# A change to a kernel

A Trainium2 kernel in raw Bass for eight cores. Each change is traced through the code before it is run; then its result is given, and at the end why.

## The inputs

The reference program's inputs, by name, type and shape, before any split over the cores:

~~~text
L0_attn_x: float32 [1, 2048, 128]
L0_attn_theta_log: float32 [64]
L0_attn_nu_log: float32 [64]
L0_attn_gamma_log: float32 [64]
L0_attn_B_re: float32 [64, 128]
L0_attn_B_im: float32 [64, 128]
L0_attn_C_re: float32 [128, 64]
L0_attn_C_im: float32 [128, 64]
L0_attn_D: float32 [128]
L0_ffn_W_qkv: float32 [128, 384]
L0_ffn_b_qkv: float32 [384]
L0_ffn_W_gate: float32 [128, 8]
L0_ffn_b_gate: float32 [8]
L0_ffn_W_experts: float32 [8, 128, 128]
L0_ffn_b_experts: float32 [8, 128]
L1_attn_w_qkv: float32 [128, 3072]
L1_attn_w_out: float32 [1024, 128]
L1_ffn_W1: float32 [128, 512]
L1_ffn_b1: float32 [512]
L1_ffn_W2: float32 [512, 128]
L1_ffn_b2: float32 [128]
~~~

## The kernel

This version passes the check below. Parts that the changes do not touch are left out, as marked.

~~~python
from contextlib import ExitStack
import numpy as np
import concourse.bass as bass
import concourse.mybir as mybir
FP32 = mybir.dt.float32
BF16 = mybir.dt.bfloat16
I32 = mybir.dt.int32
ALU = mybir.AluOpType
ACT = mybir.ActivationFunctionType
AX = mybir.AxisListType
NCORES = 8
P = 128
S, D = 2048, 128
HALF = 16
GLOB = 64
OWN = (S - GLOB) // NCORES
WIN = HALF + OWN
NQ = GLOB + WIN
REST = S - WIN
NCOL = S + GLOB
CH = 512
NC = S // CH
# ... lines 23 to 27 left out
NE = 8
H0, HD0 = 16, 8
NP0 = H0 // 2
# ... lines 31 to 35 left out
BLOCKS = 2
BG = GLOB // NCORES // BLOCKS
BQ = OWN // BLOCKS
# ... lines 39 to 41 left out
GQ = GLOB + HALF
assert BG + BQ == P
TILES = [slice(0, P)] + [slice(GQ + BQ * b - BG, GQ + BQ * (b + 1)) for b in range(BLOCKS)]
QT = len(TILES)
NQP = QT * P
NEG = -1.0e30
BIG = 3.0e38
# ... lines 49 to 60 stand in the diff
KPS = 2
SPP = NT // KPS
NSTEP = NP0 * SPP
UNITS = [(kc, t) for kc in range(NC) for t in range(5)]
NU = len(UNITS)
SCANS = [(half, t) for half in range(NC // 2) for t in range(5)]
NSCAN = len(SCANS)
SCAN_RING = 4
# ... lines 69 to 78 stand in the diff
    EXTRA.setdefault(_s, []).append(_job)
def lay_out_jobs():
    groups = []
    for p in range(1, NP0):
        for kc in range(NC):
# ... lines 84 to 90 stand in the diff
        jobs.append(("scan", 0, n))
        if n == TURN_LAG:
            jobs.append(("turn_left", 0, 0))
    def next_group():
# ... lines 95 to 117 stand in the diff
JOBS, PRE, BESIDE = lay_out_jobs()
FIRST_SCAN = [job[0] for job in JOBS].index("scan")
LAST_SCAN = max(j for j, job in enumerate(JOBS) if job[0] == "scan")
SCALAR_KINDS = ("u",)
# ... lines 122 to 125 left out
def drains(j):
    return sum(drained_by(i) == drained_by(j) for i in range(j + 1))
# ... lines 128 to 130 left out
def job_index(kind, p, at=0):
    return JOBS.index((kind, p, at))
def build(nc):
    def dram(name, shape, dt=FP32, kind="ExternalInput"):
        return nc.dram_tensor(name, shape, dt, kind=kind).ap()
# ... lines 136 to 147 left out
    be_in = dram("be_in", [NE, D])
    wqkv1_in = dram("wqkv1_in", [D, 3 * H1 * HD1])
    wout_in = dram("wout_in", [H1 * HD1, D])
    W1_in = dram("W1_in", [D, NI * P])
    b1_in = dram("b1_in", [P, NI])
    W2_in = dram("W2_in", [NI * P, D])
    b2_in = dram("b2_in", [D])
# ... lines 155 to 161 stand in the diff
            return ctx.enter_context(nc.sbuf_tensor(name, shape, dt))
        def sem(name):
            return ctx.enter_context(nc.semaphore(name))
        x_res = sb("x_res", [P, QT, D])
        ident = sb("ident", [P, P])
        xqT = sb("xqT", [P, NQ])
        gate_sb = sb("gate_sb", [P, QT, D])
# ... lines 169 to 189 left out
        kop = cut(NP0 * S // 2).bitcast(BF16).rearrange("p (a n) -> p a n", a=NP0)
# ... lines 191 to 205 left out
        xT = sb("xT", [P, NCOL])
        partsK = sb("partsK", [P, 3, S], BF16)
        partsQ = sb("partsQ", [P, 3, NQ], BF16)
        qleft = sb("qleft", [P, 3, H0, NLEFT], BF16)
        blocks = sb("blocks", [P, H0], BF16)
        qop = sb("qop", [P, NP0, NQ], BF16)
        qneg = sb("qneg", [P, LEFT], BF16)
        NPROBS, NPT = 4, 3
# ... lines 214 to 221 stand in the diff
        w_in = sb("w_in", [P, NCOL])
        state = w_in
        NSLOT = 5
        p1 = rot_x[:, 0:NSLOT * 2 * KW].rearrange("p (s g n) -> p s g n", s=NSLOT, g=2)
        st_cos = sb("st_cos", [P, NQ])
        st_sin = sb("st_sin", [P, NQ])
        outT0 = sb("outT0", [P, 2, NQ])
# ... lines 229 to 232 left out
        prm = sb("prm", [P, 3])
# ... lines 234 to 244 left out
        wg_sb = sb("wg_sb", [P, NE])
        bg_all = sb("bg_all", [P, NE])
        we_sb = sb("we_sb", [P, NE, D])
        be_sb = sb("be_sb", [NE + 1, D])
        logits = sb("logits", [P, QT, NE])
        gmax = sb("gmax", [P, QT])
        gsum = sb("gsum", [P, QT])
        gates = sb("gates", [P, QT, NE])
# ... lines 253 to 255 left out
        combT = sb("combT", [NE + 1, NQP])
# ... lines 257 to 264 left out
        left_rows = sb("left_rows", [2, P], BF16)
# ... lines 266 to 269 left out
        ps = ctx.enter_context(nc.psum_tensor("ps", [P, 8, CH], FP32))
# ... lines 271 to 273 left out
        def ring(j):
            return ps[:, ring_bank(j), :]
        SCAN_BANKS = 3
        def scan_bank(n):
            return ps[:, n % SCAN_BANKS, :]
        consts_made = sem("consts_made")
        ident_made = sem("ident_made")
        av_zeroed = sem("av_zeroed")
        vst_ones = sem("vst_ones")
        rows_zeroed = sem("rows_zeroed")
# ... lines 284 to 289 stand in the diff
        x_loaded = [sem(f"x_loaded{g}") for g in range(NC)]
        xres_loaded = sem("xres_loaded")
        prm_loaded = sem("prm_loaded")
        w0_loaded = sem("w0_loaded")
        gw_loaded = sem("gw_loaded")
# ... lines 295 to 307 left out
        filled = sem("filled")
        act_drained = sem("act_drained")
        dve_drained = sem("dve_drained")
        xq_made = sem("xq_made")
        hi_done = sem("hi_done")
        mid_done = sem("mid_done")
        lo_done = sem("lo_done")
        qleft_made = sem("qleft_made")
        q_stored = sem("q_stored")
        q_loaded = sem("q_loaded")
        ones_loaded = sem("ones_loaded")
        k_loaded = [sem(f"k_loaded{p}") for p in range(NP0)]
        k_half_loaded = sem("k_half_loaded")
        left_loaded = sem("left_loaded")
        gate_steps = sem("gate_steps")
        gate_max = sem("gate_max")
        gexp_in = sem("gexp_in")
        gexp_done = sem("gexp_done")
# ... lines 326 to 333 left out
        ring_filled = sem("ring_filled")
        ring_drained = sem("ring_drained")
        scan_filled = sem("scan_filled")
        scan_copied = sem("scan_copied")
# ... lines 338 to 344 left out
        gate0_steps = sem("gate0_steps")
        stats1_done = sem("stats1_done")
        std1_done = sem("std1_done")
        rstd1_done = sem("rstd1_done")
# ... lines 349 to 359 stand in the diff
            nth[kind, c] = (n, seen[eng], b)
        drained = {"act": act_drained, "dve": dve_drained}
        def bank(kind, c):
            return ps[:, nth[kind, c][2], :]
        def before(n):
            same = [m for m in range(n) if pre[m][2] == pre[n][2]]
            return pre[same[-1]] if same else None
        XG = [list(range(0, 5))] + [list(range(4 * g + 1, 4 * g + 5)) for g in range(1, NC)]
        LEVELS = S.bit_length() - 1
        EARLY = (NP0 - 1) * 2 * HD0
# ... lines 370 to 380 stand in the diff
        def part_of(m, a):
            return partsQ[:, a, :] if m == 0 else partsK[:, 2 - a, CH * (m - 1):CH * m]
        def flat(a):
            return a[:, :, :].rearrange("p t d -> p (t d)")
        def layer0_sync(sp):
            for g in range(NC):
                sp.dma_start(x_sb[:, 4 * g + 1:4 * g + 5, :],
                             x_in[CH * g:CH * (g + 1), :].rearrange("(t p) d -> p t d", p=P))\
                  .then_inc(x_loaded[g], 16)
                if g == 0:
# ... lines 391 to 425 stand in the diff
            sp.wait_ge(filled, nth["xT", NC - 1][0] + 1)
            sp.dma_start(decay, keep_in.rearrange("(a n) -> a n", a=1).broadcast_to([P, NCOL])).then_inc(keep_loaded, 16)
            sp.dma_start(we_sb[:, :, :], we_in.rearrange("e d f -> d e f")).then_inc(moe_loaded, 16)
            sp.dma_start(be_sb[0:NE, :], be_in).then_inc(moe_loaded, 16)
            sp.dma_start(be_sb[NE:NE + 1, :], bv_in).then_inc(moe_loaded, 16)
            sp.dma_start(x_res[0:GLOB, 0, :], x_in[S:NCOL, :]).then_inc(xres_loaded, 16)
            for t, tokens in enumerate(TILES):
                first = max(tokens.start, GLOB)
# ... lines 434 to 439 left out
            sp.dma_start(b2_all[:, :], b2_in.rearrange("(a n) -> a n", a=1).broadcast_to([P, D])).then_inc(l1_loaded, 16)
# ... lines 441 to 445 left out
        def layer0_gpsimd(pool):
            pool.memset(ones[:, :], 1.0).then_inc(consts_made, 1)
# ... lines 448 to 454 left out
            pool.affine_select(out=lower[:, :, :], in_=lower[:, :, :], compare_op=ALU.is_gt, fill=0.0,
                               base=0, pattern=[[1, NE], [-1, NE]], channel_multiplier=0).then_inc(consts_made, 1)
            pool.affine_select(out=blocks[:, :], in_=blocks[:, :], compare_op=ALU.is_ge, fill=0.0,
                               base=0, pattern=[[-HD0, H0]], channel_multiplier=1).then_inc(consts_made, 1)
# ... lines 459 to 539 left out
        def layer0_scalar(act):
# ... lines 541 to 563 left out
            def high(m):
                kind, c, n = ("q", 0, NQ) if m == 0 else ("k", m - 1, CH)
                act.wait_ge(filled, nth[kind, c][0] + 1)
                act.activation(part_of(m, 0), bank(kind, c)[:, 0:n], ACT.Identity,
                               bias=bqk_col[:, min(m, 1):min(m, 1) + 1]).then_inc(hi_done, 1)
            def middle(m):
                n = NQ if m == 0 else CH
                act.wait_ge(dve_drained, nth["q", 0][1] if m == 0 else nth["k", m - 1][1])
                act.activation(part_of(m, 1), rest[:, m % 3, 0:n], ACT.Copy).then_inc(mid_done, 1)
# ... lines 573 to 584 left out
            def drain_u(j):
                c = JOBS[j][1]
                n = GLOB if c < 0 else CH
                act.wait_ge(ring_filled, j + 1)
                act.activation(rot_x[:, cols_of(c)], ring(j)[:, 0:n], ACT.Identity, scale=eprm[:, 2:3])\
                   .then_inc(ring_copied, 1)
            def copy_rows(j):
                p = JOBS[j][1]
                act.wait_ge(ring_filled, j + 1)
                act.activation(qop[64:64 + SHIFT, p, 0:LEFT], ring(j)[64:64 + SHIFT, 0:LEFT], ACT.Copy)\
                   .then_inc(rows_copied, 1)
            def drain_v(c):
                drain("v", c, vst[:, TPC * c:TPC * (c + 1), :, 0:HD0],
                      bank("v", c).rearrange("p (t h d) -> p t h d", h=H0, d=HD0))
# ... lines 599 to 613 stand in the diff
                if n >= SCAN_RING:
                    act.wait_ge(ring_drained, drains(scans[n - SCAN_RING]))
# ... lines 616 to 626 stand in the diff
                if p >= 2:
                    act.wait_ge(ring_filled, job_index("out", p - 2) + 1)
                act.activation(outT0[:, p % 2, 0:NQ], av_ps, ACT.Copy).then_inc(out_drained, 1)
            for s in range(NSTEP):
                if 0 <= s - DECAY_AT < NC + 1:
                    act.wait_ge(keep_loaded, 16)
                    cols = cols_of(s - DECAY_AT if s - DECAY_AT < NC else -1)
                    act.activation(decay[:, cols], decay[:, cols], ACT.Identity, scale=r_col[:, 0:1]).then_inc(decay_done, 1)
                p, kk = s // SPP, s % SPP
                if kk == 1 and p > 0:
                    drain_out(p - 1)
                for e in (2 * s, 2 * s + 1):
                    act.wait_ge(scores_ready, e + 1)
# ... lines 640 to 652 stand in the diff
            act.wait_ge(z_sum, 3)
            act.activation(ez[:, :, EARLY:D], attn_sb[:, :, EARLY:D], ACT.Exp, scale=-1.0).then_inc(z_exp, 1)
            act.wait_ge(stats1_done, 2 * QT + 1)
            act.activation(std[:, 0:QT], var_eps[:, 0:QT], ACT.Sqrt).then_inc(std1_done, 1)
        def layer0_tensor(pe):
            def fill_pre(n):
                kind, c, b, eng = pre[n]
                prev = before(n)
                if prev:
                    pe.wait_ge(drained[prev[3]], nth[prev[0], prev[1]][1])
# ... lines 663 to 670 left out
                elif kind == "q":
                    pe.wait_ge(w0_loaded, 2 * 16)
                    pe.wait_ge(act_drained, nth["xT", 0][1])
                    pe.matmul(to[:, 0:GLOB], w0_sb[:, 0, :], xT[:, S:NCOL], start=True, stop=True)
                    mm = pe.matmul(to[:, GLOB:NQ], w0_sb[:, 0, :], xT[:, 0:WIN], start=True, stop=True)
                elif kind == "k":
                    pe.wait_ge(act_drained, nth["xT", c][1])
                    mm = pe.matmul(to, w0_sb[:, 1, :], xT[:, cols_of(c)], start=True, stop=True)
                elif kind == "logits":
                    pe.wait_ge(gw_loaded, 2 * 16)
                    pe.wait_ge(xq_made, 2)
# ... lines 682 to 684 left out
                elif kind == "v":
                    for t in range(TPC):
                        mm = pe.matmul(to[:, P * t:P * (t + 1)], xT[:, CH * c + P * t:CH * c + P * (t + 1)],
                                       w0_sb[:, 2, :], start=True, stop=True)
                else:
                    assert False
                mm.then_inc(filled, 1)
            def max_scores(to, p, kc, t, queries=None, start=True, stop=True):
                keys = slice(CH * kc, CH * (kc + 1))
# ... lines 694 to 704 stand in the diff
                last = same_bank_before(j)
                if last is None:
                    return
                if drained_by(last) == "act":
                    pe.wait_ge(ring_copied, drains(last))
                else:
# ... lines 711 to 719 stand in the diff
                    if at < 2:
                        pe.wait_ge(dve_drained, nth["k", 2 * at][1])
                    if at == 0:
                        pe.wait_ge(qleft_made, 3)
                    pe.wait_ge(lo_done, at + 2)
                    for r in range(NPROD):
# ... lines 726 to 750 stand in the diff
                    pe.wait_ge(ident_made, 1)
                    for a in range(3):
                        cols = slice(A0 + P * a, A0 + P * (a + 1)) if a < 2 else slice(0, GLOB)
                        for first in (True, False):
                            for g in range(2):
                                rows, t = (slice(0, P), 2 * a + g) if a < 2 else (slice(GLOB * g, GLOB * (g + 1)), 4)
                                left = neg_max[rows, p, t:t + 1].broadcast_to([rows.stop - rows.start, SHIFT]) if first \
# ... lines 758 to 760 left out
                elif kind == "turn_left":
                    pe.wait_ge(joined, 2)
                    pe.wait_ge(ident_made, 1)
                    pe.matmul(ring(j)[0:2, 0:P], neg_left[:, 0:1].broadcast_to([P, 2]), ident[:, :], start=True, stop=False)
                    mm = pe.matmul(ring(j)[0:2, 0:P], left_hi[:, :], ident_bf[:, :], start=False, stop=True)
                elif kind == "out":
                    pe.wait_ge(out_drained, p + 1)
                    for t in range(QT):
                        mm = pe.matmul(ring(j)[:, GLOB * t:GLOB * (t + 1)], outT0[:, p % 2, TILES[t]], fold[:, :],
                                       start=True, stop=True)
                elif kind == "u":
# ... lines 772 to 777 stand in the diff
                        mm = pe.transpose(ring(j)[0:NE, P * t:P * (t + 1)], gates[:, t, :], ident[:, :])
                elif kind == "bias":
                    pe.wait_ge(moe_loaded, 3 * 16)
                    pe.wait_ge(ring_drained, drains(job_index("combT", 0)))
                    for t in range(QT):
                        mm = pe.matmul(ring(j)[:, P * t:P * (t + 1)], combT[:, P * t:P * (t + 1)], be_sb[:, :],
# ... lines 784 to 794 left out
                mm.then_inc(ring_filled, 1)
            def scores_T(e):
                s, i = e // 2, e % 2
                p, kt = s // SPP, KPS * (s % SPP) + i
                if kt == 0:
                    pe.wait_ge(ring_drained, drains(job_index("turn", p)))
                    pe.wait_ge(rows_copied, p + 1)
# ... lines 802 to 808 stand in the diff
            def values(s):
                p, kk = s // SPP, s % SPP
                pe.wait_ge(probs_ready, 2 * s + 2)
# ... lines 812 to 816 left out
                        mm = pe.matmul(av_ps[32 * j:32 * j + SUM, :], vst[:, KPS * kk + i, 2 * p + g, :],
                                       probs[:, (2 * s + i) % NPROBS, g, :], start=(kk == 0), stop=(kk == SPP - 1))
                mm.then_inc(probs_used, 1)
# ... lines 820 to 826 stand in the diff
                fill_pre(n)
            for n, j in enumerate(lefts):
                fill_ring(j)
                if n < len(beside_left):
                    fill_pre(beside_left[n])
            for j in range(len(lefts), PRE):
                fill_ring(j)
# ... lines 834 to 841 stand in the diff
            pe.wait_ge(av_zeroed, 1)
            for s in range(NSTEP):
                beside = list(BESIDE[s])
                last = [j for j in beside if JOBS[j][0] == "turn"]
                beside = [j for j in beside if j not in last]
                first = sum(JOBS[j][0] != "max" for j in beside)
                if first < len(beside):
# ... lines 849 to 862 left out
        def layer0_vector(dve):
# ... lines 864 to 876 left out
            def normalise(g):
# ... lines 878 to 882 left out
                for t in tiles[:-1]:
                    dve.tensor_scalar(xn_sb[:, t, :], x_sb[:, t, :], mv[:, t, 0:1], rstd[:, t:t + 1],
                                      ALU.subtract, ALU.mult).then_inc(xn_done, 1)
            def reduce_theta():
                dve.wait_ge(prm_done, 2)
                th = eprm[:, 0:1]
                dve.tensor_scalar(ang_i[:, :], th, 1.0 / (TWO_PI_HI + TWO_PI_LO), None, ALU.mult).then_inc(angle_steps, 1)
# ... lines 890 to 892 left out
                dve.scalar_tensor_tensor(out=ang[:, 1:2], in0=ang[:, 0:1], scalar=-TWO_PI_HI, in1=th,
                                         op0=ALU.mult, op1=ALU.add).then_inc(angle_steps, 1)
                dve.wait_ge(angle_steps, 3)
                dve.scalar_tensor_tensor(out=ang[:, 6:7], in0=ang[:, 0:1], scalar=-TWO_PI_LO, in1=ang[:, 1:2],
                                         op0=ALU.mult, op1=ALU.add).then_inc(angle_steps, 1)
            def halve_angle():
                dve.wait_ge(angle_steps, 4)
                dve.tensor_scalar(ang[:, 2:3], ang[:, 6:7], 0.5, None, ALU.mult).then_inc(angle_steps, 1)
                dve.wait_ge(angle_steps, 5)
                dve.scalar_tensor_tensor(out=ang[:, 7:8], in0=ang[:, 2:3], scalar=-1.0, in1=ang[:, 2:3],
                                         op0=ALU.mult, op1=ALU.max).then_inc(angle_steps, 1)
                dve.wait_ge(angle_steps, 6)
                dve.tensor_scalar(ang[:, 3:4], ang[:, 7:8], -1.0, PI_2, ALU.mult, ALU.add).then_inc(angle_steps, 1)
                dve.tensor_scalar(ang[HID:P, 2:3], ang[HID:P, 2:3], -1.0, None, ALU.mult).then_inc(angle_steps, 1)
            def remainder(m):
                kind, c, n = ("q", 0, NQ) if m == 0 else ("k", m - 1, CH)
                dve.wait_ge(hi_done, m + 1)
                if m >= 3:
                    dve.wait_ge(lo_done, m - 2)
                dve.scalar_tensor_tensor(out=rest[:, m % 3, 0:n], in0=bank(kind, c)[:, 0:n],
                                         scalar=bqk_col[:, min(m, 1):min(m, 1) + 1], in1=part_of(m, 0),
                                         op0=ALU.add, op1=ALU.subtract).then_inc(dve_drained, 1)
# ... lines 915 to 922 stand in the diff
            moments(1)
            normalise(0)
            moments(2)
# ... lines 926 to 932 left out
            dve.wait_ge(lo_done, 1)
            for a in range(3):
                dve.tensor_tensor(qleft[:, a, :, :], partsQ[:, a, LEFT:NQ].unsqueeze(1).broadcast_to([P, H0, NLEFT]),
                                  blocks[:, :].unsqueeze(2).broadcast_to([P, H0, NLEFT]), ALU.mult).then_inc(qleft_made, 1)
# ... lines 937 to 951 stand in the diff
                dve.wait_ge(ring_filled, j + 1)
                dve.tensor_reduce(to, ring(j), AX.X, ALU.max).then_inc(ring_drained, 1)
            drain_max(0)
# ... lines 955 to 960 left out
            def choose_experts():
                dve.wait_ge(gexp_done, 1)
                gstep(dve.tensor_reduce(gsum[:, :], gates[:, :, :], AX.X, ALU.add))
                gstep(dve.reciprocal(gmax[:, :], gsum[:, :]))
                gstep(dve.tensor_tensor(gates[:, :, :], gates[:, :, :], gmax[:, :].unsqueeze(2).broadcast_to([P, QT, NE]),
                                        ALU.mult))
                mine = gates[:, :, :].unsqueeze(3).broadcast_to([P, QT, NE, NE])
                other = gates[:, :, :].unsqueeze(2).broadcast_to([P, QT, NE, NE])
                gstep(dve.tensor_tensor(beats[:, :, :, :], other, mine, ALU.is_gt))
                gstep(dve.tensor_tensor(ties[:, :, :, :], other, mine, ALU.is_equal))
                dve.wait_ge(consts_made, 6)
                gstep(dve.tensor_tensor(ties[:, :, :, :].rearrange("p t e j -> p t (e j)"),
                                        ties[:, :, :, :].rearrange("p t e j -> p t (e j)"),
                                        lower[:, :, :].rearrange("p e j -> p (e j)").unsqueeze(1).broadcast_to([P, QT, NE * NE]),
                                        ALU.mult))
                gstep(dve.tensor_tensor(beats[:, :, :, :], beats[:, :, :, :], ties[:, :, :, :], ALU.add))
                gstep(dve.tensor_reduce(logits[:, :, :], beats[:, :, :, :], AX.X, ALU.add))
                dve.scalar_tensor_tensor(out=gates[:, :, :], in0=logits[:, :, :], scalar=2.0, in1=gates[:, :, :],
                                         op0=ALU.is_lt, op1=ALU.mult).then_inc(comb_done, 1)
            def join_left():
                dve.wait_ge(hi_zeroed, 2)
                dve.tensor_reduce(neg_left[:, 0:1], left_max[:, :], AX.X, ALU.max, negate=True).then_inc(joined, 1)
                dve.tensor_reduce(left_hi[:, 1:2], left_max[:, :], AX.X, ALU.max).then_inc(joined, 1)
            def join(p):
                found = scan_max[:, :] if p == 0 else tile_max[:, p, :]
                found = found.rearrange("p (k t) -> p t k", t=5)
                dve.tensor_reduce(neg_max[:, p, :], found, AX.X, ALU.max, negate=True).then_inc(joined, 1)
                dve.tensor_reduce(max_hi[:, p, :, 1], found, AX.X, ALU.max).then_inc(joined, 1)
            def z_part(cols, n):
                z = attn_sb[:, :, cols]
                dve.tensor_tensor(z, z, gate_sb[:, :, cols], ALU.add).then_inc(z_sum, 1)
                dve.wait_ge(z_sum, 2 * n + 1)
                dve.tensor_tensor(y_sb[:, :, cols], y_sb[:, :, cols], z, ALU.mult).then_inc(z_sum, 1)
            def x1_part(cols, n):
# ... lines 995 to 997 left out
                dve.tensor_scalar(e, e, 1.0, None, ALU.add).then_inc(gate0_steps, 1)
# ... lines 999 to 1001 left out
                dve.tensor_tensor(e, e, y_sb[:, :, cols], ALU.mult).then_inc(gate0_steps, 1)
                dve.wait_ge(gate0_steps, 4 * n + 3)
                dve.tensor_tensor(x_res[:, :, cols], x_res[:, :, cols], e, ALU.add).then_inc(gate0_steps, 1)
            def scan():
                dve.wait_ge(decay_done, NC + 1)
                dve.wait_ge(rot_done, 3 * len(SEGS))
                for n, (cols, phases) in enumerate(SEGS):
                    if n == 1:
                        dve.wait_ge(scan_done, 1)
# ... lines 1011 to 1029 stand in the diff
                    if kind == "max" and UNITS[at] == (NC - 1, 3):
                        dve.wait_ge(ring_drained, drains(j))
                        join(p)
                        if p == NP0 - 1:
                            scan()
                elif kind == "scan":
                    dve.wait_ge(scan_copied, at + 1)
                    dve.tensor_tensor_reduce(
                        scan_out[:, at % SCAN_RING, :], ring(j), scan_in[:, at % SCAN_RING, :], 1.0, -BIG,
                        ALU.add, ALU.max, scan_max[:, at:at + 1]).then_inc(ring_drained, 1)
                    if at == NSCAN - 1:
                        dve.wait_ge(ring_drained, drains(j))
                        join(0)
# ... lines 1043 to 1050 stand in the diff
                    dve.wait_ge(consts_made, 9)
                    dve.tensor_copy(combT[0:NE, :], ring(j)[0:NE, 0:NQP]).then_inc(ring_drained, 1)
                elif kind == "bias":
                    dve.tensor_copy(flat(gate_sb), ring(j)[:, 0:NQP]).then_inc(ring_drained, 1)
                    dve.wait_ge(ring_drained, drains(j))
                elif kind == "moe":
# ... lines 1057 to 1065 left out
                    dve.sem_inc(ring_drained, 1)
                elif kind == "y":
                    dve.tensor_copy(y_sb[:, p, :], ring(j)[:, 0:D]).then_inc(ring_drained, 1)
                    dve.wait_ge(ring_drained, drains(j))
                else:
                    if p == NP0 - 1:
                        dve.wait_ge(sum_steps, NE * QT)
# ... lines 1073 to 1075 left out
                    dve.wait_ge(ring_filled, j + 1)
                    sums = ring(j)[:, 0:QT * GLOB].rearrange("p (t g d) -> p t g d", g=2, d=32)
                    rden = rden0[:, :].rearrange("p (t g) -> p t g", g=2)
                    dve.reciprocal(rden, sums[:, :, :, HD0]).then_inc(out_rden, 1)
# ... lines 1080 to 1135 left out
        for n, (kind, c, eng) in enumerate(pre1):
# ... lines 1137 to 1172 left out
        def layer1_tensor(pe):
            def fill1(n):
# ... lines 1175 to 1200 left out
                elif kind == "v":
                    part, half = c // 2, c % 2
# ... lines 1203 to 1215 left out
            def scores(n):
# ... lines 1217 to 1222 left out
                for to, frm in (((0, KW), 0),) if b == 0 else ((((0, GLOB), 0), ((GLOB, KW), NQ - KB))):
                    for g in range(2):
                        rows = slice(HD1 * g, HD1 * (g + 1))
# ... lines 1226 to 1228 left out
            def turn(n):
# ... lines 1230 to 1397 left out
        with nc.Block() as block:
            @block.sync
            def _(sp):
# ... lines 1401 to 1403 left out
            def _(pool):
# ... lines 1405 to 1407 left out
            def _(act):
# ... lines 1409 to 1411 left out
            def _(pe):
# ... lines 1413 to 1415 left out
            def _(dve):
# ... lines 1417 to 1429 left out
        blocks.append(np.concatenate([globals_, np.concatenate([np.zeros((BQ, GLOB)), window], axis=1)]))
# ... lines 1431 to 1470 left out
    for core in range(NCORES):
# ... lines 1472 to 1479 left out
~~~

## The check

Each version is built for the chip and then run in the instruction-level simulator with its race detector on. The run must end, and the outputs must be finite and agree with the reference within bounds. A version can fail by a data race, a semaphore race, a deadlock, NaN or inf, wrong values, a read of memory that it has not written, or a refusal by the build. The simulator fills memory that was never written with NaN and refuses most reads of bytes that still belong to an earlier tile.

## Change 1, to the kernel above

~~~diff
--- before.py
+++ after.py
@@ -49,12 +49,13 @@
 TWO_PI_HI = 6.28125
 TWO_PI_LO = 0.0019353071795864769
 PI_2 = 1.5707963267948966
-Q_PART = [0, 0, 1, 1, 0, 2]
-K_PART = [2, 1, 1, 0, 0, 0]
+Q_PART = [0, 0, 1, 0, 1, 2]
+K_PART = [0, 1, 0, 2, 1, 0]
 NPROD = len(Q_PART)
-KR = NPROD * HD0
 SHIFT = 2
-KX = SHIFT + KR
+STRIDE = SHIFT + NPROD
+HALF_ROWS = STRIDE * HD0
+assert HALF_ROWS == 64
 A0, A1, LEFT = GLOB, GLOB + P, GLOB + 2 * P
 NLEFT = NQ - LEFT
 assert NLEFT * H0 == P
@@ -69,10 +70,11 @@
 TURN_LAG = 2
 GROUPS_PER_KC = 3
 BEFORE_TURN, LEAD = 1, 2
-GAIN = 1
+GAIN = 2
+TURN_AFTER = 2
 EXTRA = {SPP * (p + 1) + 2: [("out", p, 0)] for p in range(NP0 - 1)}
 for _s, _job in [(2, ("u", -1, 0)), (3, ("u", 0, 0)), (4, ("u", 1, 0)), (5, ("u", 2, 0)), (6, ("u", 3, 0)),
-                 (44, ("combT", 0, 0)), (46, ("bias", 0, 0)),
+                 (40, ("logits", 0, 0)), (49, ("combT", 0, 0)), (51, ("bias", 0, 0)),
                  (NSTEP - 9, ("moe", 0, 0)), (NSTEP - 8, ("moe", 0, 1)), (NSTEP - 7, ("moe", 1, 0)), (NSTEP - 5, ("moe", 1, 1)),
                  (NSTEP - 4, ("moe", 2, 0)), (NSTEP - 4, ("moe", 2, 1)),
                  (NSTEP - 3, ("y", 0, 0)), (NSTEP - 2, ("y", 1, 0)), (NSTEP - 1, ("y", 2, 0))]:
@@ -84,7 +86,7 @@
             duo0, duo1, both = ([("max", p, 5 * kc + t) for t in ts] for ts in ((0, 1), (2, 3), (4,)))
             groups += [duo0, both, duo1]
     per_pair = GROUPS_PER_KC * NC
-    at, jobs, turns = 0, [], []
+    at, jobs = 0, []
     for kc in range(NC):
         jobs.append(("left", 0, kc))
     for n in range(NSCAN):
@@ -95,23 +97,23 @@
         nonlocal at
         jobs.extend(groups[at])
         at += 1
-        if turns:
-            jobs.append(("turn", turns.pop(0), 0))
-        if at % per_pair == 0:
-            turns.append(at // per_pair)
+        if at % per_pair == TURN_AFTER and at > per_pair:
+            jobs.append(("turn", at // per_pair, 0))
     for n in range(LEAD):
         if n == BEFORE_TURN:
             jobs.append(("turn", 0, 0))
         next_group()
-    pre, beside = len(jobs), []
+    pre, beside, last_group = len(jobs), [], 0
     for s in range(NSTEP):
         begin = len(jobs)
         jobs.extend(EXTRA.get(s, []))
         goal = LEAD + per_pair * (s + 1) // SPP + min(GAIN, s // 2)
         while at < min(goal, len(groups)):
             next_group()
-        if at == len(groups) and turns:
-            jobs.append(("turn", turns.pop(0), 0))
+        if at == len(groups) and ("turn", NP0 - 1, 0) not in jobs and s > last_group:
+            jobs.append(("turn", NP0 - 1, 0))
+        if at < len(groups):
+            last_group = s + 1
         beside.append(range(begin, len(jobs)))
     jobs.append(("out", NP0 - 1, 0))
     return jobs, pre, beside
@@ -155,7 +157,7 @@
     mask_in = dram("mask_in", [BLOCKS, P, KW])
     pick_in = dram("pick_in", [P, BLOCKS * BG])
     out = dram("out", [BLOCKS, P, D], kind="ExternalOutput")
-    q_heads = dram("q_heads", [H0, KR, NQ], BF16, kind="Internal")
+    q_heads = dram("q_heads", [3, 2 * HD0, NP0, NQ], BF16, kind="Internal")
     ctx = ExitStack()
     with ctx:
         def sb(name, shape, dt=FP32):
@@ -214,8 +216,9 @@
         probs = sb("probs", [P, NPROBS, 2, NQ])
         rest = probs[:, :, :, :].rearrange("p s g n -> p s (g n)")[:, :, 0:CH]
         scan_in = rest[:, 0:SCAN_RING, :]
-        ones = sb("ones", [SHIFT, CH], BF16)
+        ones = sb("ones", [2 * HD0, CH], BF16)
         ident_bf = sb("ident_bf", [P, P], BF16)
+        warm_col = sb("warm_col", [P, 1])
         cos_t = sb("cos_t", [P, S])
         sin_t = sb("sin_t", [P, S])
         rot_x = sb("rot_x", [P, NCOL])
@@ -284,6 +287,9 @@
         qop_zeroed = sem("qop_zeroed")
         hi_zeroed = sem("hi_zeroed")
         qneg_made = sem("qneg_made")
+        q0_loaded = sem("q0_loaded")
+        warmed = sem("warmed")
+        exp_warm = sem("exp_warm")
         joined = sem("joined")
         rows_copied = sem("rows_copied")
         ring_copied = sem("ring_copied")
@@ -349,11 +355,11 @@
         xn1_done = sem("xn1_done")
         pre = [("xT", -1, 0, "act"), ("xT", 0, 1, "act"), ("q", 0, 4, "dve"), ("xT", 1, 2, "act"),
                ("k", 0, 5, "dve"), ("xT", 2, 3, "act"), ("k", 1, 6, "dve"), ("xT", 3, 0, "act"), ("k", 2, 7, "dve"),
-               ("k", 3, 4, "dve"), ("logits", 0, 1, "dve"), ("v", 0, 2, "act"), ("v", 1, 3, "act")]
+               ("k", 3, 4, "dve"), ("v", 0, 3, "act")]
         FIRST_BESIDE = len(pre)
-        kinds = [("v", 2, 4), ("v", 3, 3)]
+        kinds = [("v", 1, 3), ("v", 2, 3), ("v", 3, 3)]
         pre += [(k, c, b, "act") for k, c, b in kinds]
-        beside_scan = {2 * n + 1: FIRST_BESIDE + n for n in range(len(kinds))}
+        beside_scan = {3 * n + 1: FIRST_BESIDE + n for n in range(len(kinds))}
         nth, seen = {}, {"act": 0, "dve": 0}
         for n, (kind, c, b, eng) in enumerate(pre):
             seen[eng] += 1
@@ -370,11 +376,16 @@
         def cols_of(c):
             return slice(S, NCOL) if c < 0 else slice(CH * c, CH * (c + 1))
         SEGS = [(slice(WIN, S), slice(0, REST)), (slice(0, WIN), slice(REST, S)), (slice(S, NCOL), slice(0, GLOB))]
-        RUN = 2 * HD0
-        assert K_PART == [2, 1, 1, 0, 0, 0]
+        PAIR = 2 * HD0
+        def rows_of(n):
+            return slice(n, n + STRIDE * (PAIR - 1) + 1, STRIDE)
         NEAR = 6
-        DECAY_AT = 30
-        BUSY = [24, 10, 12, 49]
+        DECAY_AT = 32
+        GEXP_AT = 42
+        GATES_AT = 44
+        LEFT_AT = 6
+        BUSY = [24, 0, 12, 49]
+        WARM = 2
         def keep_busy(pe, n, b):
             for _ in range(n):
                 pe.transpose(ps[:, b, 0:P], ident[:, :], ident[:, :])
@@ -391,35 +402,33 @@
                     sp.wait_ge(rows_zeroed, 1)
                     sp.dma_start(x_sb[0:GLOB, 0, :], x_in[S:NCOL, :]).then_inc(x_loaded[0], 16)
             sp.wait_ge(consts_made, 1)
-            for g in range(2):
-                sp.dma_start(kop[64 * g:64 * g + SHIFT, :, :].rearrange("p a (r n) -> p (a r) n", n=CH),
-                             ones[:, :].unsqueeze(1).broadcast_to([SHIFT, NP0 * NC, CH])).then_inc(ones_loaded, 16)
+            for n in range(SHIFT):
+                sp.dma_start(kop[rows_of(n), :, :].rearrange("p a (r n) -> p (a r) n", n=CH),
+                             ones[:, :].unsqueeze(1).broadcast_to([PAIR, NP0 * NC, CH])).then_inc(ones_loaded, 16)
+            sp.wait_ge(qop_zeroed, 1)
             for part, ready in ((0, hi_done), (1, mid_done), (2, lo_done)):
                 sp.wait_ge(ready, 1)
                 for r in range(NPROD):
                     if Q_PART[r] == part:
-                        rows = q_heads[:, RUN * (r // 2):RUN * (r // 2 + 1), :].rearrange("h (d i) n -> i h d n", i=2)
-                        sp.dma_start(rows[r % 2], partsQ[:, part, :]).then_inc(q_stored, 16)
-            def load_k(p, cols, loaded):
-                for g in range(2):
-                    heads, row = slice(HD0 * (2 * p + g), HD0 * (2 * p + g + 1)), 64 * g + SHIFT
-                    for slot in range(2):
-                        sp.dma_start(kop[row + RUN * slot:row + RUN * (slot + 1), p, cols],
-                                     partsK[heads, slot:slot + 2, cols]).then_inc(loaded, 16)
-                    sp.dma_start(kop[row + 2 * RUN:row + KR, p, cols],
-                                 partsK[heads, 2, cols].unsqueeze(1).broadcast_to([HD0, 2, cols.stop - cols.start]))\
-                      .then_inc(loaded, 16)
-            sp.wait_ge(lo_done, 1 + NC // 2)
-            load_k(0, slice(0, S // 2), k_loaded[0])
-            sp.wait_ge(lo_done, 1 + NC)
-            load_k(0, slice(S // 2, S), k_half_loaded)
+                        sp.dma_start(qop[rows_of(SHIFT + r), 0, :], partsQ[0:PAIR, part, :]).then_inc(q0_loaded, 16)
+            def load_k(p, cols, part, loaded):
+                for r in range(NPROD):
+                    if K_PART[r] == part:
+                        sp.dma_start(kop[rows_of(SHIFT + r), p, cols], partsK[PAIR * p:PAIR * (p + 1), 2 - part, cols])\
+                          .then_inc(loaded, 16)
+            for half, loaded in ((0, k_loaded[0]), (1, k_half_loaded)):
+                for part, ready in ((0, hi_done), (1, mid_done), (2, lo_done)):
+                    sp.wait_ge(ready, 1 + NC // 2 * (half + 1))
+                    load_k(0, slice(S // 2 * half, S // 2 * (half + 1)), part, loaded)
             for p in range(1, 3):
-                load_k(p, slice(0, S), k_loaded[p])
+                for part in range(3):
+                    load_k(p, slice(0, S), part, k_loaded[p])
             sp.dma_start(BT[:, :], BT_in).then_inc(rec_loaded, 16)
             sp.dma_start(CT[:, :, :], CT_in.rearrange("a k m -> k a m")).then_inc(rec_loaded, 16)
             sp.dma_start(D_col[:, :], D_in).then_inc(rec_loaded, 16)
             for p in range(3, NP0):
-                load_k(p, slice(0, S), k_loaded[p])
+                for part in range(3):
+                    load_k(p, slice(0, S), part, k_loaded[p])
             sp.wait_ge(ring_copied, drains(job_index("u", NC - 1)))
             for g in range(2):
                 sp.dma_start(w_in[HID * g:HID * (g + 1), :], rot_x[HID * (1 - g):HID * (2 - g), :]).then_inc(swapped, 16)
@@ -599,15 +608,11 @@
             high(NC)
             middle(NC - 1)
             middle(NC)
-            act.wait_ge(q_stored, NPROD * 16)
-            for g in range(2):
-                act.dma_start(qop[64 * g + SHIFT:64 * g + KX, :, :], q_heads.rearrange("(p g) r n -> g r p n", g=2)[g])\
-                   .then_inc(q_loaded, 16)
-            act.wait_ge(gexp_in, 1)
-            act.activation(gates[:, :, :], logits[:, :, :], ACT.Exp).then_inc(gexp_done, 1)
+            for part in range(3):
+                act.wait_ge(lo_done, 1)
+                act.dma_start(q_heads[part].rearrange("e p n -> p e n"), partsQ[:, part, :]).then_inc(q_stored, 16)
             act.wait_ge(vst_ones, 1)
             drain_v(0)
-            drain_v(1)
             scans = [j for j, job in enumerate(JOBS) if job[0] == "scan"]
             for n in range(NSCAN):
                 act.wait_ge(scan_filled, n + 1)
@@ -616,11 +621,17 @@
                 act.activation(scan_in[:, n % SCAN_RING, :], scan_bank(n), ACT.Relu).then_inc(scan_copied, 1)
                 if n in beside_scan:
                     drain_v(pre[beside_scan[n]][1])
-            act.wait_ge(ring_drained, drains(job_index("turn_left", 0)))
-            for g in range(2):
-                act.dma_start(qop[64 * g:64 * g + SHIFT, :, LEFT:NQ],
-                              left_rows[:, :].rearrange("a (b g n) -> a b g n", g=2, n=NLEFT)[:, :, g, :])\
-                   .then_inc(left_loaded, 16)
+                if n == 0:
+                    act.wait_ge(q_stored, 3 * 16)
+                if n < NPROD:
+                    act.dma_start(qop[rows_of(SHIFT + n), 1:NP0, :], q_heads[Q_PART[n], :, 1:NP0, :]).then_inc(q_loaded, 16)
+                if n == LEFT_AT:
+                    act.wait_ge(ring_drained, drains(job_index("turn_left", 0)))
+                    for g in range(2):
+                        act.dma_start(qop[64 * g:64 * g + SHIFT, :, LEFT:NQ],
+                                      left_rows[:, :].rearrange("a (b g n) -> a b g n", g=2, n=NLEFT)[:, :, g, :])\
+                           .then_inc(left_loaded, 16)
+            act.activation(warm_col[:, :], prm[:, 0:1], ACT.Exp).then_inc(exp_warm, 1)
             copy_rows(job_index("turn", 0))
             def drain_out(p):
                 act.wait_ge(probs_used, SPP * (p + 1))
@@ -640,13 +651,12 @@
                     if s >= 2:
                         act.wait_ge(probs_used, s - 1)
                     act.activation(probs[:, e % NPROBS, :, :], exp_ps[e % 2], ACT.Exp, scale=SC0).then_inc(probs_ready, 1)
-                    if e % 2 == 0:
-                        for j in BESIDE[s - 1] if s > 0 else ():
-                            if JOBS[j][0] == "turn":
-                                copy_rows(j)
-                        for j in BESIDE[s]:
-                            if JOBS[j][0] == "u":
-                                drain_u(j)
+                    for j in BESIDE[s]:
+                        if JOBS[j][0] == ("u", "turn")[e % 2]:
+                            (drain_u, copy_rows)[e % 2](j)
+                if s == GEXP_AT:
+                    act.wait_ge(gexp_in, 1)
+                    act.activation(gates[:, :, :], logits[:, :, :], ACT.Exp).then_inc(gexp_done, 1)
             drain_out(NP0 - 1)
             act.wait_ge(z_sum, 1)
             act.activation(ez[:, :, 0:EARLY], attn_sb[:, :, 0:EARLY], ACT.Exp, scale=-1.0).then_inc(z_exp, 1)
@@ -694,11 +704,11 @@
                 queries = qop[:, p, :] if queries is None else queries
                 if t == 4:
                     for g in range(2):
-                        rows = slice(64 * g, 64 * g + KX)
+                        rows = slice(64 * g, 64 * (g + 1))
                         mm = pe.matmul(to[GLOB * g:GLOB * (g + 1), :], queries[rows, 0:GLOB], kop[rows, p, keys],
                                        start=start, stop=stop)
                 else:
-                    first, rows = (A0, A1)[t // 2], slice(64 * (t % 2), 64 * (t % 2) + KX)
+                    first, rows = (A0, A1)[t // 2], slice(64 * (t % 2), 64 * (t % 2 + 1))
                     mm = pe.matmul(to, queries[rows, first:first + P], kop[rows, p, keys], start=start, stop=stop)
                 return mm
             def ring_free(j):
@@ -711,9 +721,14 @@
                     pe.wait_ge(ring_drained, drains(last))
                 if JOBS[last][0] == "turn":
                     pe.wait_ge(rows_copied, JOBS[last][1] + 1)
+            def keep_warm(n):
+                for _ in range(n):
+                    mm = pe.matmul(ps[:, 4, :], ident_bf[:, :], partsK[:, 2, 0:CH], start=True, stop=True)
+                return mm
             def fill_ring(j):
                 kind, p, at = JOBS[j]
-                ring_free(j)
+                if kind != "scan":
+                    ring_free(j)
                 if j + 1 < len(JOBS) and kind == "max" and UNITS[at][1] in (0, 2):
                     ring_free(j + 1)
                 if kind == "left":
@@ -726,25 +741,34 @@
                         mm = pe.matmul(ring(j), qleft[:, Q_PART[r], :, :].rearrange("p h n -> p (h n)"),
                                        partsK[:, 2 - K_PART[r], CH * at:CH * (at + 1)], start=(r == 0), stop=(r == NPROD - 1))
                 elif kind == "scan":
+                    half, t = SCANS[at]
+                    if t in (1, 3):
+                        return
+                    both = (at, at + 1) if t < 4 else (at,)
                     if at == 0:
-                        pe.wait_ge(k_loaded[p], 16 * 2 * 3)
-                        pe.wait_ge(q_loaded, 2 * 16)
+                        pe.wait_ge(k_loaded[p], 16 * NPROD)
+                        pe.wait_ge(q0_loaded, NPROD * 16)
                         pe.wait_ge(ones_loaded, 2 * 16)
-                        pe.wait_ge(qop_zeroed, 2)
-                        pe.wait_ge(qneg_made, 2)
-                        pe.wait_ge(act_drained, nth["v", 0][1])
-                        pe.wait_ge(dve_drained, nth["logits", 0][1])
+                        pe.wait_ge(qneg_made, 1)
+                        pe.wait_ge(ident_made, 1)
+                        pe.wait_ge(act_drained, nth["xT", NC - 1][1])
                     if at == NSCAN // 2:
-                        pe.wait_ge(k_half_loaded, 16 * 2 * 3)
-                    half, t = SCANS[at]
-                    if at >= SCAN_BANKS:
-                        pe.wait_ge(scan_copied, at - SCAN_BANKS + 1)
-                    mm = max_scores(ring(j), p, 2 * half, t)
-                    max_scores(scan_bank(at), p, 2 * half + 1, t, stop=False)
-                    max_scores(scan_bank(at), p, 2 * half, t, qneg[:, :], start=False).then_inc(scan_filled, 1)
+                        pe.wait_ge(k_half_loaded, 16 * NPROD)
+                    for n in both:
+                        ring_free(j + n - at)
+                        if n >= SCAN_BANKS:
+                            pe.wait_ge(scan_copied, n - SCAN_BANKS + 1)
+                    for n in both:
+                        max_scores(ring(j + n - at), p, 2 * half, t + n - at).then_inc(ring_filled, 1)
+                    for n in both:
+                        max_scores(scan_bank(n), p, 2 * half + 1, t + n - at, stop=False)
+                    for n in both:
+                        max_scores(scan_bank(n), p, 2 * half, t + n - at, qneg[:, :], start=False).then_inc(scan_filled, 1)
+                    keep_warm(WARM)
+                    return
                 elif kind == "max":
                     if at == 0:
-                        pe.wait_ge(k_loaded[p], 16 * 2 * 3)
+                        pe.wait_ge(k_loaded[p], 16 * NPROD)
                     mm = max_scores(ring(j), p, *UNITS[at])
                 elif kind == "turn":
                     pe.wait_ge(joined, 2 * (p + 2))
@@ -772,6 +796,11 @@
                     if p < 0:
                         pe.wait_ge(rec_loaded, 3 * 16)
                     mm = pe.matmul(ring(j)[:, 0:GLOB if p < 0 else CH], BT[:, :], xT[:, cols_of(p)], start=True, stop=True)
+                elif kind == "logits":
+                    pe.wait_ge(gw_loaded, 2 * 16)
+                    pe.wait_ge(xq_made, 2)
+                    for t in range(QT):
+                        mm = pe.matmul(ring(j)[:, NE * t:NE * (t + 1)], xqT[:, TILES[t]], wg_sb[:, :], start=True, stop=True)
                 elif kind == "combT":
                     pe.wait_ge(comb_done, 1)
                     for t in range(QT):
@@ -802,7 +831,7 @@
                 if e >= 2:
                     pe.wait_ge(probs_ready, e - 1)
                 for g in range(2):
-                    rows = slice(64 * g, 64 * g + KX)
+                    rows = slice(64 * g, 64 * (g + 1))
                     mm = pe.matmul(exp_ps[e % 2][:, g, :], kop[rows, p, P * kt:P * (kt + 1)], qop[rows, p, :],
                                    start=True, stop=True)
                 mm.then_inc(scores_ready, 1)
@@ -820,7 +849,7 @@
             pe.wait_ge(consts_made, 5)
             keep_busy(pe, BUSY[0], 7)
             lefts = [j for j in range(PRE) if JOBS[j][0] == "left"]
-            beside_left = range(FIRST_BESIDE - 3, FIRST_BESIDE)
+            beside_left = range(FIRST_BESIDE - 1, FIRST_BESIDE)
             for n in range(beside_left.start):
                 if pre[n][0] == "q":
                     keep_busy(pe, BUSY[1], 7)
@@ -834,8 +863,7 @@
                 if JOBS[j][0] == "scan" and JOBS[j][2] in beside_scan:
                     fill_pre(beside_scan[JOBS[j][2]])
                 if j == LAST_SCAN:
-                    pe.wait_ge(scan_copied, NSCAN - 2)
-                    keep_busy(pe, BUSY[2], (NSCAN - 3) % SCAN_BANKS)
+                    keep_warm(BUSY[2]).then_inc(warmed, 1)
             pe.wait_ge(act_drained, seen["act"])
             pe.wait_ge(scan_copied, NSCAN)
             pe.wait_ge(left_loaded, 2 * 16)
@@ -915,8 +943,7 @@
             dve.memset(x_sb[GLOB:P, 0, :], 0.0).then_inc(rows_zeroed, 1)
             dve.memset(max_hi[:, :, :, :], 0.0).then_inc(hi_zeroed, 1)
             dve.memset(left_hi[:, :], 0.0).then_inc(hi_zeroed, 1)
-            for g in range(2):
-                dve.memset(qop[64 * g:64 * g + SHIFT, :, 0:LEFT], 0.0).then_inc(qop_zeroed, 1)
+            dve.memset(qop[:, :, :], 0.0).then_inc(qop_zeroed, 1)
             reduce_theta()
             halve_angle()
             moments(0)
@@ -937,15 +964,9 @@
             remainder(2)
             remainder(3)
             remainder(4)
-            dve.wait_ge(filled, nth["logits", 0][0] + 1)
-            dve.wait_ge(gw_loaded, 2 * 16)
-            dve.tensor_tensor(logits[:, :, :], bank("logits", 0)[:, 0:QT * NE].rearrange("p (t e) -> p t e", e=NE),
-                              bg_all[:, :].unsqueeze(1).broadcast_to([P, QT, NE]), ALU.add).then_inc(dve_drained, 1)
-            dve.wait_ge(dve_drained, nth["logits", 0][1])
-            dve.tensor_reduce(gmax[:, :], logits[:, :, :], AX.X, ALU.max).then_inc(gate_max, 1)
-            dve.wait_ge(gate_max, 1)
-            dve.tensor_tensor(logits[:, :, :], logits[:, :, :], gmax[:, :].unsqueeze(2).broadcast_to([P, QT, NE]),
-                              ALU.subtract).then_inc(gexp_in, 1)
+            dve.wait_ge(qop_zeroed, 1)
+            dve.wait_ge(q0_loaded, NPROD * 16)
+            dve.tensor_scalar(qneg[:, :], qop[:, 0, 0:LEFT], -1.0, None, ALU.mult).then_inc(qneg_made, 1)
             def drain_max(j):
                 kind, p, at = JOBS[j]
                 to = left_max[:, at:at + 1] if kind == "left" else tile_max[:, p, at:at + 1]
@@ -1011,19 +1032,14 @@
                     dve.tensor_tensor_scan(state[:, cols], decay[:, cols], rot_x[:, cols],
                                            state[:, S - 1:S] if n == 1 else 0.0, ALU.mult, ALU.add).then_inc(scan_done, 1)
             for j, (kind, p, at) in enumerate(JOBS):
+                if j == BESIDE[GATES_AT][0]:
+                    choose_experts()
                 if j == 0 or drained_by(j) == "act":
                     continue
-                if kind in ("scan", "turn", "turn_left", "y", "combT", "bias", "moe"):
+                if kind in ("scan", "turn", "turn_left", "y", "logits", "combT", "bias", "moe"):
                     dve.wait_ge(ring_filled, j + 1)
                 if kind in ("left", "max"):
                     drain_max(j)
-                    if kind == "left" and at == 1:
-                        dve.wait_ge(q_loaded, 2 * 16)
-                        for g in range(2):
-                            rows = slice(64 * g, 64 * g + KX)
-                            dve.wait_ge(qop_zeroed, 2)
-                            dve.tensor_scalar(qneg[rows, :], qop[rows, 0, 0:LEFT], -1.0, None, ALU.mult).then_inc(qneg_made, 1)
-                        choose_experts()
                     if kind == "left" and at == NC - 1:
                         dve.wait_ge(ring_drained, drains(j))
                         join_left()
@@ -1043,8 +1059,17 @@
                 elif kind == "turn":
                     dve.tensor_copy(qop[0:SHIFT, p, 0:LEFT], ring(j)[0:SHIFT, 0:LEFT]).then_inc(ring_drained, 1)
                     if p == 0:
-                        dve.wait_ge(act_drained, seen["act"])
+                        dve.wait_ge(warmed, 1)
                         dve.memset(av_ps, 0.0).then_inc(av_zeroed, 1)
+                elif kind == "logits":
+                    dve.wait_ge(gw_loaded, 2 * 16)
+                    dve.tensor_tensor(logits[:, :, :], ring(j)[:, 0:QT * NE].rearrange("p (t e) -> p t e", e=NE),
+                                      bg_all[:, :].unsqueeze(1).broadcast_to([P, QT, NE]), ALU.add).then_inc(ring_drained, 1)
+                    dve.wait_ge(ring_drained, drains(j))
+                    dve.tensor_reduce(gmax[:, :], logits[:, :, :], AX.X, ALU.max).then_inc(gate_max, 1)
+                    dve.wait_ge(gate_max, 1)
+                    dve.tensor_tensor(logits[:, :, :], logits[:, :, :], gmax[:, :].unsqueeze(2).broadcast_to([P, QT, NE]),
+                                      ALU.subtract).then_inc(gexp_in, 1)
                 elif kind == "turn_left":
                     dve.tensor_copy(left_rows[:, :], ring(j)[0:2, 0:P]).then_inc(ring_drained, 1)
                 elif kind == "combT":
~~~

### Trace

1. Hunks in order.
- Constants: Q_PART/K_PART reordered; KR and KX replaced by STRIDE = 8, HALF_ROWS = 64.
- Schedule: GAIN 2, TURN_AFTER 2; a logits job at step 40, combT 49, bias 51. TURN_LAG = 2 is only context.
- lay_out_jobs: "turn" jobs placed by TURN_AFTER, the last one by last_group.
- q_heads becomes [3, 16, 8, NQ]; ones has 16 rows; warm_col is new; semaphores q0_loaded, warmed, exp_warm are new.
- pre: logits leaves, v0 in bank 3, v1..v3 beside scans 1, 4, 7 in bank 3.
- rows_of, LEFT_AT, GEXP_AT, GATES_AT, WARM, BUSY.
- Sync: ones, qop pair 0 and kop loads by interleaved rows.
- Scalar: three q_heads stores; six qop loads among scans; left rows at scan 6; warm Exp; gates Exp at step 42.
- Tensor: 64-row operands; keep_warm on bank 4; scans filled two at a time; logits job; LAST_SCAN warm-up.
- Vector: whole qop memset, qneg after pair 0, choose_experts at BESIDE[44][0], logits drain, av_zeroed after warmed.

2. Row layout. rows_of(n) is n, n+8, ..., n+120: 16 partitions. For n = 7 the slice stops at 128, which fits. kop rows_of(2+r) takes partsK[16p:16p+16], so head 2p lands in partitions 0..63 and head 2p+1 in 64..127. The product pairs (0,0),(0,1),(1,0),(0,2),(1,1),(2,0) are the old set in another order, and partsK uses index 2 - part on both sides. The ones rows meet zeros in qop except rows 64g and 64g+1, because `dve.memset(qop[:, :, :], 0.0)` clears the rest. The layout agrees with itself.

3. Pair 0 loads. The sync queue waits qop_zeroed 1, then hi_done, mid_done, lo_done at 1, and issues six DMAs, q0_loaded = 96. kop half 0 waits each part at 3, half 1 at 5; each semaphore reaches 96 and the tensor queue waits for 16 * NPROD = 96. qneg waits q0_loaded 96 and qop_zeroed 1. These are full counts, as completion needs.

4. Stores to q_heads. [8, 16, NQ] is written from 128 partitions in the order 16p + e, which matches. q_stored 48 is waited for at scan n = 0, before the reads of q_heads. That DRAM order is closed.

5. Loads from q_heads: who waits for q_loaded? `act.dma_start(qop[rows_of(SHIFT + n), 1:NP0, :], ...).then_inc(q_loaded, 16)` runs for n = 0..5, total 96. Both shown waits on q_loaded, `pe.wait_ge(q_loaded, 2 * 16)` in the scan branch and the vector one after left 1, are removed. The first readers of qop[:, 1, :] are the "max" jobs of pair 1 in PRE (LEAD = 2). Their branch waits for `k_loaded[p]` and ring_free only; max_scores has no wait. The PRE loop on the tensor queue is printed and has none either. left_loaded is waited for after PRE, and it is another DMA's semaphore; the Trainium skill's DMA page says that completion is not FIFO per issuing engine. So the matmuls of pair 1 read qop while nothing orders the DMA writes before them. This is a data race on the printed lines.

6. Scan pairing: does job index j + 1 hold the next scan? lay_out_jobs appends lefts at 0..3, scan0 = 4, scan1 = 5, scan2 = 6. Then `if n == TURN_LAG` with 2 appends turn_left = 7, so scan3 = 8, scan4 = 9, scan5 = 10.
- At at = 0: both = (0, 1), ring(4), ring(5). Right.
- At at = 2, t = 2: both = (2, 3), and `ring(j + n - at)` gives ring(6) and ring(7). Index 7 is turn_left, not scan 3.
- ring_filled had 6 after scan 1; this call brings it to 8.

7. Following that on. The tensor queue next runs fill_ring(7): ring_free(7) waits for the job before it in that bank, then joined 2 and ident_made, and two matmuls write ring(7)[0:2, 0:P]. The vector queue at job 7 waits `ring_filled, 8`, already met by the score matmul of tile 3, and runs `tensor_copy(left_rows[:, :], ring(j)[0:2, 0:P])`. Its read and the turn_left matmul touch the same bytes of one PSUM bank with no semaphore between them. Joined 2 comes from join_left after left 3, which is before job 7, so it does not order them. The PSUM page makes two engines on one bank and quadrant a collision.

8. After it, scan 3 (job 8) returns at `if t in (1, 3)`. Ring_filled reaches 9 from turn_left, and the vector engine reads ring(8), where tile 3 was never put. That alone would give a wrong maximum, but later than the race. For at = 5 and 7 the indices 10, 11 and 12, 13 are adjacent, so only one pair is hit. Total increments stay one per job, so no hang comes from this.

9. Bank 4 and warm-up. Left 3 waits lo_done 5, so remainder 4 has read bank 4 before keep_warm. v0..v3 use bank 3 and wait for its drains. The memset of av_ps waits for warmed, which follows the last keep_warm. Scan banks 0..2 wait for xT 3. The location of av_ps and ring_bank is left out.

10. Gates. The logits job at step 40 precedes GEXP_AT = 42. BESIDE[44] is not empty: the goal goes from 70 to 71 there. choose_experts waits for gexp_done, which needs scores only to step 42. combT at 49 follows. No cycle is seen.

11. Weighing. Two unordered accesses stand. In order of execution the first is ring(7): turn_left's matmul against the vector copy released by tile 3's increment. The second is pair 1's read of qop with no wait on q_loaded. The wrong maximum comes behind the first. The race detector is expected to stop the run at the first of them.

Verdict before the run: it fails with a data race (chance of passing: 3 in 100).

### Result

The version failed with a data race.

~~~text
PsumBankConflict: PSUM bank conflict (core 0): DVE READ(ps) and the earlier PE WRITE(ps) both use PSUM bank 5, partitions 0-31, and nothing orders them: the earlier instruction is PE instruction #97 and engine DVE is only synchronized with PE instructions through #92.
Prior Instruction I-1231 :  PE Matmult out=[dt.float32@ps_set+2560:[[4096, 2], [1, 128]]] in=[dt.bfloat16@ident_bf_set:[[128, 128], [1, 128]], dt.bfloat16@left_hi_set:[[2, 128], [1, 2]]] start_tensor_calc=False stop_tensor_calc=True tile_size=(128, 32) tile_position=(0, 0)  update:S[ring_filled]++1
Current Instruction I-3202 : DVE TensorCopy wait:S[ring_filled]>=8 out=[dt.bfloat16@left_rows_set:[[128, 2], [1, 128]]] in=[dt.float32@ps_set+2560:[[4096, 2], [1, 128]]]  update:S[ring_drained]++1
~~~

## Trying a fix

Steps 6 and 7 found it: PE #97 is `turn_left`'s second matmul into bank 5, and I-3202 is vector job 7, released at `ring_filled` 8 by scan 3. `TURN_LAG = 3` keeps pair (2, 3) adjacent. Step 5's missing `q_loaded` wait is mended too.

~~~diff
--- before.py
+++ after.py
@@ -68,5 +68,5 @@
 NSCAN = len(SCANS)
 SCAN_RING = 4
-TURN_LAG = 2
+TURN_LAG = 3
 GROUPS_PER_KC = 3
 BEFORE_TURN, LEAD = 1, 2
@@ -770,4 +770,5 @@
                     if at == 0:
                         pe.wait_ge(k_loaded[p], 16 * NPROD)
+                        pe.wait_ge(q_loaded, NPROD * 16)
                     mm = max_scores(ring(j), p, *UNITS[at])
                 elif kind == "turn":
~~~

Scans 2 and 3 become jobs 6 and 7 and `turn_left` job 8, so each `ring_filled` count again belongs to its own job; later indices stay. The wait for 96 comes after all six loads can be issued, so no cycle arises. The remaining risk is the left-out `ring_bank` and buffers aliased in left-out lines, such as those of the moved gate work, which the first fault may have hidden. Chance of passing: 82 in 100.

The patched version passed the check.

The run confirms that the two edits together pass; the patched version was not run on a chip. They cure the two orderings and keep the paired filling. `TURN_LAG = 3` puts `turn_left` one scan later in the job list. The `q_loaded` line was never tested alone, and its repeats for later pairs add nothing once 96 is reached. An assert in `lay_out_jobs` that paired scans are neighbours would guard the layout.

## Why change 1 failed

The rule that decides the case follows from the code: a wait on a count does not by itself order a reader behind what the producer issues after the work that brought the count there, so reaching j + 1 must imply that job j is written. In the passing kernel each fill_ring call filled one job and ended in one ring_filled increment, so the count j + 1 meant that job j was written. In the change, `ring(j + n - at)` sent tile 3 to `turn_left`'s ring, and its increment brought the count to 8 before `turn_left`'s matmuls were issued.

The second fault's rule is that, where nothing else orders a DMA's writes before it, a reader of the DMA's bytes must come after a wait for the full count of that DMA's semaphore, its own wait or one that it is ordered behind. Before the change the scan branch waited for q_loaded ahead of every max job.

The Trainium skill's PSUM page says that two engines on one bank and quadrant at the same time raise a hardware error, and that colliding reads mostly return wrong data. Even without overlap in time, left_rows could take scores, and scan 3 would read a ring it never filled, so a chip could give wrong results too (not run).

The trace in hindsight. Steps 6 and 7 decided it, and both hold.

Step 5's second fault, pair 1 reading qop with no wait on q_loaded, was not reported, since the run stopped first. The patched version does not have it: `pe.wait_ge(q_loaded, NPROD * 16)` waits for all six loads, 96. That the detector would have reported it alone is likely, not run.

Step 8's wrong maximum was also not reached, and the new job order removes it. Step 9 left the places of av_ps and ring_bank open; the message settles only that ring(7) is bank 5.

To carry over. When a producer begins to fill two jobs of a list per call, check at every pair that each computed index names the job it is meant for (here, that the two are neighbours in the list) and that no count is reached before the job it stands for is written. When waits on a DMA's semaphore are removed, look for the first reader of each slice it writes.
